# Masked cross-attention followed by a feed-forward layer with lookup-table weights

A Trainium2 kernel in raw Bass, and a series of changes to it. Each change is traced through the code, then its result is given.

The kernel runs 16 batches of masked cross-attention, then a gated SiLU feed-forward pass over the stored result. In each batch the tensor engine walks 16 steps of four tiles: scores for the row maxima five head blocks ahead, transposed scores, the value products, and jobs from `JOBS` that project q, k and v of the next batch, turn the maxima (T) or unpack weights by one-hot products (L0 to L7). Every job writes one of two `ps_j` slots, chosen by its index in the job order, and `before_job` waits until the job two places earlier has been read out. The vector engine reduces the maxima, empties q, k, v and T and builds `onehot`; the scalar engine does the exponentials, rounding and weight copies; the sync queue stacks operands, gathers outputs and reloads `idx_in`. Counting semaphores order the engines, with awaited values computed from the batch and the step.

## The inputs

The reference program's inputs, by name, type and shape:

~~~text
x: float32 [16, 256, 512]
ctx_2048: float32 [16, 256, 512]
mask_Bx1x2048_fk1: float32 [16, 1, 512]
L0_xattn_Wq: float32 [256, 256]
L0_xattn_bq: float32 [256]
L0_xattn_Wk: float32 [256, 256]
L0_xattn_bk: float32 [256]
L0_xattn_Wv: float32 [256, 256]
L0_xattn_bv: float32 [256]
L0_ffn_lut: float32 [16]
L0_ffn_gate_idx: int32 [1376, 512]
L0_ffn_up_idx: int32 [1376, 512]
L0_ffn_down_idx: int32 [512, 1376]
~~~

## The kernel

This version passes the check below. Parts that the changes do not touch are left out, as marked.

~~~python
from contextlib import ExitStack
import concourse.bass as bass
from concourse import mybir
ALU = mybir.AluOpType
ACT = mybir.ActivationFunctionType
X = mybir.AxisListType.X
F32 = mybir.dt.float32
F16 = mybir.dt.float16
BF16 = mybir.dt.bfloat16
I32 = mybir.dt.int32
U32 = mybir.dt.uint32
P = 128
B, C, T = 16, 256, 512
H, D = 16, 16
INTER, LUT = 1376, 16
KT = T // P
IT = -(-INTER // P)
ILAST = INTER - (IT - 1) * P
GATE0, UP0, DOWN0 = 0, KT * INTER, 2 * KT * INTER
WCOLS = DOWN0 + IT * T
WB = WCOLS // B
CH = WB // 4
NEG = 1.0e6
EPS = 1e-5
SLOTS = 6
QPART = (0, 0, 1, 0, 2, 1)
KPART = (0, 1, 0, 2, 0, 1)
MROW = SLOTS * D
XROW = MROW + SLOTS
SROWS = XROW + 2
DW = D + 1
GT = 512
GTT = GT // P
JOBS = {0: ["L0"], 1: ["L1"], 2: ["L2"], 3: ["T", "L3"], 4: ["q"], 5: ["k"], 6: ["v"], 7: ["T"],
        8: ["L4"], 9: ["L5"], 10: ["L6"], 11: ["T", "L7"], 12: ["q"], 13: ["k"], 14: ["v"], 15: ["T"]}
SBANKS = 3
STEPS = 16
ORDER = [(g, name) for g in range(STEPS) for name in JOBS[g]]
LAST_ORDER = [(g, name) for g, name in ORDER if name[0] == "L" or (name == "T" and g < 15)]
NJ = len(ORDER)
AHEAD = 5
FIRST = ["q", "k", "v", "q", "k", "v", "T"]
PER = {c: sum(name[0] == c for _, name in ORDER) for c in "LqkvT"}
def max_bank(m):
    return m % (4 * H) % SBANKS
def max_bank_before(m):
    return next(k for k in range(m - 1, -99, -1) if max_bank(k) == max_bank(m))
def wait(eng, sem, value):
    if not (isinstance(value, int) and value <= 0):
        eng.wait_ge(sem, value)
def settle(eng, sem):
    eng.sem_inc(sem, 1)
def batches(eng, body):
    body(0, 0)
    body(1, 1)
    with eng.Fori(1, B // 2 - 1) as pair:
        body(pair * 2, 0)
        body(pair * 2 + 1, 1)
    body(B - 2, 0, load=False)
    body(B - 1, 1, load=False, last=True)
def jobs_of(last):
    return LAST_ORDER if last else ORDER
def ordinal(b, k, last=False):
    order, back = (ORDER, b - 1) if k < 0 else (jobs_of(last), b)
    kind = order[k][1][0]
    here = sum(name[0] == kind for _, name in order[:k % len(order) + 1])
    return kind, FIRST.count(kind) + PER[kind] * back + here
def build(nc, x, ctx, mask, wq, bq, wk, bk, wv, bv, lut, idx, out):
    xmid = nc.dram_tensor("xmid", [B, C, T], F32, kind="Internal").ap()
    mask_rows = nc.dram_tensor("mask_rows", [B, 2, SLOTS, T], BF16, kind="Internal").ap()
    den_rows = nc.dram_tensor("den_rows", [2, H // 2, T], F32, kind="Internal").ap()
    with ExitStack() as keep:
        w_hi = keep.enter_context(nc.sbuf_tensor("w_hi", [P, WCOLS], F16))
        w_lo = keep.enter_context(nc.sbuf_tensor("w_lo", [P, WCOLS], F16))
        scales = keep.enter_context(nc.sbuf_tensor("scales", [P, 4], F32))
        ident16 = keep.enter_context(nc.sbuf_tensor("ident16", [P, P], F16))
# ... lines 77 to 81 left out
def attention(nc, st, x, ctx, mask, wq, bq, wk, bk, wv, bv, lut, idx, xmid, mask_rows, den_rows,
              w_hi, w_lo, scales, ident16):
    def sb(name, shape, dt=F32):
        return st.enter_context(nc.sbuf_tensor(name, shape, dt))
    def sem(name):
        return st.enter_context(nc.semaphore(name))
# ... lines 88 to 128 left out
    ps_s = st.enter_context(nc.psum_tensor("ps_s", [P, SBANKS, 512], F32))
    ps_t = st.enter_context(nc.psum_tensor("ps_t", [P, 2, 512], F32))
    ps_o = st.enter_context(nc.psum_tensor("ps_o", [P, 512], F32))
    ps_j = st.enter_context(nc.psum_tensor("ps_j", [P, 2, 512], F32))
# ... lines 133 to 159 left out
    job_done = sem("job_done")
    emptied = {"q": sem("q_out"), "k": sem("k_out"), "v": sem("v_out"), "T": sem("max_out"), "L": sem("w_out")}
    max_in = sem("max_in")
    hot_rdy = sem("hot_rdy")
# ... lines 164 to 173 left out
    NSTACK = 16 * (2 * SLOTS + 2)
    def jobs_through(b, k):
        return len(FIRST) + NJ * b + k + 1
    with nc.Block() as block:
        @block.sync
        def _(sp):
            def load_inputs(b, par):
                sp.dma_start(x_in[:], x[bass.ds(b, 1), :, :].rearrange("o (t p) f -> p (o t) f", p=P)).then_inc(inp, 16)
                sp.dma_start(c_in[:], ctx[bass.ds(b, 1), :, :].rearrange("o (t p) f -> p (o t) f", p=P)).then_inc(inp, 16)
                sp.dma_start(mb[:, par, :], mask[bass.ds(b, 1), 0, :].to_broadcast([P, T])).then_inc(inp, 16)
                with nc.allow_non_contiguous_dma("512 mask values, positions to the partitions"):
                    sp.dma_start(mcol[:, par, :], mask[bass.ds(b, 1), 0, :].rearrange("o (j p) -> p (o j)", p=P)
                                 ).then_inc(inp, 16)
            def stack(b, half, readers):
                sp.wait_ge(parts_rdy, b * 4 + 2 * half + 2)
                settle(sp, settled)
                wait(sp, t_done, readers)
                for slot in range(SLOTS):
                    for dst, src, part in ((qs, qp, QPART[slot]), (ks, kp, KPART[slot])):
                        sp.dma_start(dst[slot * D:(slot + 1) * D, half, :, :],
                                     src[:, part, :]).then_inc(stack_in[half], 16)
                for side, dst in ((0, qs), (1, ks)):
                    rows = mask_rows[bass.ds(b, 1), side, :, :].rearrange("o s t -> (o s) t")
                    sp.dma_start(dst[MROW:XROW, half, :, :],
                                 rows.unsqueeze(1).to_broadcast([SLOTS, 8, T])).then_inc(stack_in[half], 16)
            def gather(b, s):
                if isinstance(b, int) and 4 * b + s == 0:
                    return
                half, g2 = ((s - 1) % 4) // 2, (s - 1) % 2
                sp.wait_ge(o_rdy, b * 4 + s)
                settle(sp, settled)
                wait(sp, res_rdy, b * 2 + (-2, -1, -1, 0)[s])
                for i in range(4):
                    sp.dma_start(num[64 * g2 + 16 * i:64 * g2 + 16 * i + 16, half, :],
                                 o_sb[32 * i:32 * i + 16, g2, :]).then_inc(gathered[g2], 16)
                sp.dma_start(den[32 * g2:32 * g2 + 32, half, :], o_sb[D:P:32, g2, :]).then_inc(gathered[g2], 16)
            def max_rows(n, half, g2):
                sp.wait_ge(emptied["T"], n + 1)
                for part in range(2):
                    sp.dma_start(qs[XROW + part:XROW + part + 1, half, 4 * g2:4 * g2 + 4, :],
                                 mt[:, g2, part, :]).then_inc(max_in, 16)
# ... lines 215 to 223 left out
            for side in range(2):
                sp.wait_ge(mparts_rdy, side + 1)
                for slot in range(SLOTS):
                    part = (QPART, KPART)[side][slot]
                    src = o_sb[0:B, side, :] if part < 2 else xr[0:B, :]
                    at = part if part < 2 else side
                    sp.dma_start(mask_rows[:, side, slot, :],
                                 src.bitcast(BF16)[:, at * T:(at + 1) * T]).then_inc(mrow_out, 16)
            sp.wait_ge(mem_rdy, 1)
            sp.wait_ge(mrow_out, 2 * 16 * SLOTS)
            stack(0, 0, 0)
            sp.wait_ge(xn_rdy, 1)
            sp.wait_ge(cm_rdy, 1)
            load_inputs(1, 1)
            max_rows(0, 0, 0)
            def body(b, par, load=True, last=False):
                stack(b, 1, b * 64)
                gather(b, 0)
                max_rows(b * 4 + 1, 0, 1)
                gather(b, 1)
                max_rows(b * 4 + 2, 1, 0)
                if load:
                    sp.wait_ge(xn_rdy, b + 2)
                    settle(sp, settled)
                    sp.wait_ge(cm_rdy, b + 2)
                    settle(sp, settled)
                    sp.wait_ge(emptied["v"], b * 2 + 2)
                    settle(sp, settled)
                    load_inputs(b + 2, par)
                if not last:
                    sp.wait_ge(idx_used, b * 4 + 4)
                    settle(sp, settled)
                    sp.dma_start(idx_in[:], idx[:, bass.ds(b + 1, 1), :]).then_inc(idx_sem, 16)
                    stack(b + 1, 0, b * 64 + 32)
                gather(b, 2)
                max_rows(b * 4 + 3, 1, 1)
                gather(b, 3)
                if not last:
                    max_rows(b * 4 + 4, 0, 0)
            batches(sp, body)
            gather(B, 0)
        @block.gpsimd
        def _(pool):
            pool.memset(ident[:], 0.0).then_inc(ident_rdy, 1)
            pool.wait_ge(ident_rdy, 1)
            pool.affine_select(out=ident[:], in_=ident[:], compare_op=ALU.not_equal, fill=1.0, base=0,
                               pattern=[[-1, P]], channel_multiplier=1).then_inc(ident_rdy, 1)
            def mask_context(b, par, jobs):
                pool.wait_ge(inp, (b + 1) * 64)
                wait(pool, job_done, jobs)
                for t in range(2):
                    ins = pool.tensor_tensor(cm[:, t, :], c_in[:, t, :], mb[:, par, :], ALU.mult)
                ins.then_inc(cm_rdy, 1)
            def inv_std(b):
                pool.wait_ge(var_rdy, b + 1)
                pool.tensor_tensor(rstd[:], ve[:], mhalf[:], ALU.pow).then_inc(rstd_rdy, 1)
            pool.wait_ge(half_rdy, 1)
            mask_context(0, 0, 0)
            inv_std(0)
            def finish(b, half):
                u = b * 2 + half
                pool.wait_ge(rden_rdy, u + 1)
                settle(pool, settled)
                pool.dma_start(den_rows[half, :, :].rearrange("h (c t) -> (h c) t", t=64),
                               rden[:, half, :]).then_inc(bounce, 16)
                wait(pool, stored, u * 16)
                settle(pool, settled)
                pool.dma_start(xr[:], x[bass.ds(b, 1), half * P:(half + 1) * P, :]
# ... lines 292 to 306 left out
            def load_tm(b, par):
                m8 = mask[bass.ds(b, 1), 0, :].rearrange("o (c t) -> o c t", t=64)
                pool.dma_start(tm[:, par, :], m8.to_broadcast([8, 8, 64])).then_inc(tm_in, 16)
            def body(b, par, load=True, last=False):
                if not last:
                    mask_context(b + 1, 1 - par, jobs_through(b, -1))
                    inv_std(b + 1)
                load_tm(b, par)
                if not (isinstance(b, int) and b == 0):
                    finish(b - 1, 1)
                finish(b, 0)
# ... lines 318 to 322 left out
        def _(act):
            def round_part(b, half, which, part):
                parts = (qp, kp)[which]
                if part == 0:
                    act.wait_ge(emptied["qk"[which]], b * 2 + (half + 1))
                    if half == 0:
                        wait(act, stack_in[1], b * NSTACK)
                    else:
                        act.wait_ge(stack_in[0], (b + 1) * NSTACK)
                else:
                    act.wait_ge(rest_rdy, b * 4 + (2 * half + which + 1))
                act.activation(parts[:, part, :], (full, rest)[part][:], ACT.Copy).then_inc(rounded, 1)
            def take_out(n, p2, before):
                act.wait_ge(pv_done, n * 4 + 4)
                wait(act, gathered[p2], before * GATHER)
                act.activation(o_sb[:, p2, :], ps_o[:], ACT.Copy).then_inc(o_rdy, 1)
            for half in range(2):
# ... lines 340 to 342 left out
            def body(b, par, load=True, last=False):
                order = jobs_of(last)
                for g in range(STEPS):
                    for i in range(4):
                        m = 4 * g + i
                        act.wait_ge(t_done, b * 64 + (m + 1))
                        if i == 0:
                            wait(act, pv_done, b * 16 + (g - 1))
                        act.activation(probs[:, g % 2, i, :], ps_t[:, m % 2, :], ACT.Exp,
                                       scale=0.25).then_inc(exp_done, 1)
                        for gk, name in order:
                            if gk == g - 1 and name in "qk" and i % 2 == 0:
                                round_part(b + 1, g // 8, "qk".index(name), i // 2)
                    s = g // 4
                    p2, before = (s - 1) % 2, b * 2 + (-1, 0, 0, 1)[s]
                    if not (isinstance(b, int) and b == 0 and s == 0):
                        if g % 4 == 0:
                            take_out(b * 4 + (s - 1), p2, before)
                    for k, (gk, name) in enumerate(order):
                        if gk == g and name[0] == "L":
                            c, part = int(name[1]) // 2, int(name[1]) % 2
                            act.wait_ge(job_done, jobs_through(b, k))
                            w = (w_hi, w_lo)[part]
                            act.activation(w[:, bass.ds(b * WB + c * CH, CH)], ps_j[:, k % 2, 0:CH],
                                           ACT.Copy).then_inc(emptied["L"], 1)
            act.wait_ge(mem_rdy, 1)
            act.wait_ge(mrow_out, 2 * 16 * SLOTS)
# ... lines 370 to 372 left out
        def _(dve):
            class Chain:
                base, per, b, k = 0, 0, 0, 0
            def link(ins):
                Chain.k += 1
                ins.then_inc(dv, 1)
                dve.wait_ge(dv, Chain.b * Chain.per + (Chain.base + Chain.k))
            dve.memset(mhalf[:], -0.5).then_inc(half_rdy, 1)
            def norm_stats(b):
                dve.wait_ge(inp, (b + 1) * 64)
                for t in range(2):
                    ins = dve.bn_stats(stats[:, t, :], x_in[:, t, :])
                link(ins)
                settle(dve, settled)
                for t in range(2):
                    ins = dve.bn_aggr(mv[:, t, :], stats[:, t, :])
                link(ins)
                dve.tensor_scalar(ve[:], mv[:, :, 1], EPS, None, ALU.add).then_inc(var_rdy, 1)
            def normalise(b, jobs):
                dve.wait_ge(rstd_rdy, b + 1)
                wait(dve, job_done, jobs)
                for t in range(2):
                    ins = dve.tensor_scalar(xn[:, t, :], x_in[:, t, :], mv[:, t, 0:1], rstd[:, t:t + 1],
                                            ALU.subtract, ALU.mult)
                ins.then_inc(xn_rdy, 1)
            def cut(parts, stage, cuts):
                if stage == 1:
                    dve.wait_ge(rounded, cuts * 2 + 1)
                    dve.tensor_tensor(rest[:], full[:], parts[:, 0, :], ALU.subtract).then_inc(rest_rdy, 1)
                if stage == 3:
                    dve.wait_ge(rounded, cuts * 2 + 2)
                    dve.tensor_tensor(parts[:, 2, :], rest[:], parts[:, 1, :], ALU.subtract
                                      ).then_inc(parts_rdy, 1)
            def take_q(b, par, half, job, slot):
                dve.wait_ge(job_done, job)
                dve.scalar_tensor_tensor(out=full[:], in0=ps_j[:, slot, :], scalar=b_sb[:, half:half + 1],
                                         in1=mb[:, par, :], op0=ALU.add, op1=ALU.mult).then_inc(emptied["q"], 1)
            def take_k(b, par, half, job, slot):
                dve.wait_ge(job_done, job)
                dve.scalar_tensor_tensor(out=full[:], in0=mb[:, par, :], scalar=b_sb[:, 2 + half:3 + half],
                                         in1=ps_j[:, slot, :], op0=ALU.mult, op1=ALU.add
                                         ).then_inc(emptied["k"], 1)
            def take_v(b, par, half, job, slot, j):
                if j == 0:
                    dve.wait_ge(job_done, job)
                    wait(dve, pv_done, (b - 1) * 16)
                ins = dve.scalar_tensor_tensor(
                    out=vt[:, par, half, j, :, 0:D],
                    in0=bv_b[:, half * P:(half + 1) * P].rearrange("p (h d) -> p h d", d=D),
                    scalar=mcol[:, par, j:j + 1],
                    in1=ps_j[:, slot, j * P:(j + 1) * P].rearrange("p (h d) -> p h d", d=D),
                    op0=ALU.mult, op1=ALU.add)
                if j == 3:
                    ins.then_inc(emptied["v"], 1)
            def take_max(n, g2, job, slot):
                dve.wait_ge(job_done, job)
                wait(dve, max_in, (n - 1) * 32)
                link(dve.tensor_scalar(mt[:, g2, 0, :], ps_j[0:16, slot, 0:P], -1.0, None, ALU.mult))
                dve.scalar_tensor_tensor(out=mt[:, g2, 1, :], in0=ps_j[0:16, slot, 0:P], scalar=-1.0,
                                         in1=mt[:, g2, 0, :], op0=ALU.mult, op1=ALU.subtract
                                         ).then_inc(emptied["T"], 1)
            def maxima(b, hb, i):
                m = 4 * hb + i
                dve.wait_ge(s_done, b * 64 + (m + 1))
                col = 4 * (hb % 4) + i
                dve.tensor_reduce(mx[:, (hb // 4) % 2, col:col + 1], ps_s[:, max_bank(m), :], X,
                                  ALU.max).then_inc(mx_done, 1)
            def hot(b, c, job, quarter):
                if quarter == 0:
                    dve.wait_ge(idx_sem, (b + 1) * 16)
                    wait(dve, hot_rdy, b * 4 + c)
                    wait(dve, job_done, job)
                    dve.tensor_copy(idxf[:], idx_in[:, c * CH:(c + 1) * CH]).then_inc(idx_used, 1)
                    dve.wait_ge(idx_used, b * 4 + (c + 1))
                for j in range(4 * quarter, 4 * quarter + 4):
                    ins = dve.tensor_scalar(onehot[:, c % 2, j, :], idxf[:], float(j), None, ALU.is_equal)
                if quarter == 3:
                    ins.then_inc(hot_rdy, 1)
            def masked_inverse(b, par, half):
                u = b * 2 + half
                for p2 in range(2):
                    dve.wait_ge(gathered[p2], (u + 1) * GATHER)
                dve.wait_ge(tm_in, (b + 1) * 16)
                link(dve.reciprocal(rden[:, half, :], den[:, half, :]))
                wait(dve, bounce, (u - 1) * 16)
                dve.tensor_tensor(rden[:, half, :], rden[:, half, :], tm[:, par, :], ALU.mult
                                  ).then_inc(rden_rdy, 1)
# ... lines 460 to 489 left out
            for side in range(2):
                if side == 0:
                    link(dve.tensor_copy(mres, mrow))
                else:
                    link(dve.tensor_scalar(mres, mrow, -1.0, 4.0 * NEG, ALU.add, ALU.mult))
                mpart = o_sb[0:B, side, :].bitcast(BF16).rearrange("p (s t) -> p s t", t=T)
# ... lines 496 to 504 left out
            for half in range(2):
# ... lines 506 to 511 left out
                for j in range(4):
                    take_v(0, 0, half, 3 * half + 3, (3 * half + 3) % 2, j)
                if half == 0:
                    prepare_table()
            for h in range(AHEAD):
                for i in range(4):
                    maxima(0, h, i)
                if h == 3:
                    take_max(0, 0, 7, 1)
            for quarter in range(4):
                hot(0, 0, 0, quarter)
            Chain.base, Chain.per, Chain.k = Chain.k, LINKS, 0
            def body(b, par, load=True, last=False):
                order = jobs_of(last)
                Chain.b, Chain.k = b, 0
                last_of = {name: jobs_through(b, k) for k, (_, name) in enumerate(order)}
                for g in range(STEPS):
                    hb = g + AHEAD
                    for i in range(4):
                        if hb < H or not last:
                            maxima(b, hb, i)
                        for k, (gk, name) in enumerate(order):
                            if gk == g and name == "T" and i == 0:
                                take_max(b * 4 + (g // 4 + 1), (g // 4 + 1) % 2, jobs_through(b, k), k % 2)
                            if gk == g - 1 and name == "q":
                                cut(qp, i, b * 4 + (4 + 2 * (g // 8)))
                            if gk == g - 1 and name == "k":
                                cut(kp, i, b * 4 + (5 + 2 * (g // 8)))
                            if gk == g - 1 and name == "v":
                                take_v(b + 1, 1 - par, g // 8, jobs_through(b, k), k % 2, i)
                        if g == 0:
                            hot(b, 1, jobs_through(b, -1), i)
                        if g == 2:
                            hot(b, 2, last_of["L1"], i)
                        if g == 4:
                            hot(b, 3, last_of["L3"], i)
                        if g == 10 and not last:
                            hot(b + 1, 0, last_of["L5"], i)
                    for k, (gk, name) in enumerate(order):
                        if gk != g:
                            continue
                        job, half = jobs_through(b, k), g // 8
                        if name == "q":
                            take_q(b + 1, 1 - par, half, job, k % 2)
                        if name == "k":
                            take_k(b + 1, 1 - par, half, job, k % 2)
                    if g == 0 and not last:
                        norm_stats(b + 1)
                    if g == 2 and not last:
                        normalise(b + 1, jobs_through(b, -1))
                    if g == 8 and not (isinstance(b, int) and b == 0):
                        masked_inverse(b - 1, 1 - par, 1)
                    if g == 15:
                        masked_inverse(b, par, 0)
                if isinstance(b, int) and b == 0:
                    Chain.base -= LINKS - Chain.k
            batches(dve, body)
            Chain.base, Chain.b = Chain.base + LINKS * (B - 1) + Chain.k, 0
            Chain.k = 0
            masked_inverse(B - 1, 1, 1)
        @block.tensor
        def _(pe):
            def job_matmuls(b, name, g, slot):
                todo = []
                half = g // 8
                cols = slice(half * P, (half + 1) * P)
                if name in "qk":
                    w, src = (wq_sb, xn) if name == "q" else (wk_sb, cm)
                    for t in range(2):
                        todo.append((ps_j[:, slot, :], w[:, t, cols], src[:, t, :], t == 0, t == 1))
                if name == "v":
                    for j in range(4):
                        for t in range(2):
                            todo.append((ps_j[:, slot, j * P:(j + 1) * P], cm[:, t, j * P:(j + 1) * P],
                                         wv_sb[:, t, cols], t == 0, t == 1))
                if name[0] == "L":
                    c, part = int(name[1]) // 2, int(name[1]) % 2
                    for j in range(LUT):
                        todo.append((ps_j[:, slot, 0:CH], diag[:, part, j, :], onehot[:, c % 2, j, :],
                                     j == 0, j == LUT - 1))
                return todo
            def run(todo, count):
                for _ in range(min(count, len(todo))):
                    dst, lhs, rhs, start, stop = todo.pop(0)
                    ins = pe.matmul(dst, lhs, rhs, start=start, stop=stop)
                    if not todo:
                        ins.then_inc(job_done, 1)
            def scores_for_max(b, hb, i):
                half, h = (hb // 8) % 2, hb % 8
                m = 4 * hb + i
                wait(pe, mx_done, b * 64 + (max_bank_before(m) + 1))
                pe.matmul(ps_s[:, max_bank(m), :], qs[0:XROW, half, h, i * P:(i + 1) * P],
                          ks[0:XROW, half, h, :], start=True, stop=True).then_inc(s_done, 1)
            def turn_max(n2, slot):
                pe.transpose(ps_j[0:16, slot, 0:P], mx[:, n2, :], ident[:]).then_inc(job_done, 1)
            def before_job(b, k, last, name):
                kind, through = ordinal(b, k - 2, last)
                pe.wait_ge(emptied[kind], through)
                if name == "q":
                    pe.wait_ge(xn_rdy, b + 2)
                if name in "kv":
                    pe.wait_ge(cm_rdy, b + 2)
                if name[0] == "L":
                    pe.wait_ge(hot_rdy, b * 4 + (int(name[1]) // 2 + 1))
            def values(b, par, g):
                s, j = g // 4, g % 4
                half, h0 = s // 2, 4 * (s % 2)
                pe.wait_ge(exp_done, b * 64 + (4 * g + 4))
                if j == 0:
                    wait(pe, o_rdy, b * 4 + s)
                if g % 8 == 0:
                    pe.wait_ge(emptied["v"], b * 2 + (half + 1))
                for i in range(4):
                    ins = pe.matmul(ps_o[32 * i:32 * i + DW, :], vt[:, par, half, j, h0 + i, :],
                                    probs[:, g % 2, i, :], start=(j == 0), stop=(j == 3))
                ins.then_inc(pv_done, 1)
            pe.wait_ge(const_in, 16 * 6)
            pe.wait_ge(xn_rdy, 1)
            pe.wait_ge(cm_rdy, 1)
            for i, name in enumerate(FIRST[:6]):
                if i >= 2:
                    pe.wait_ge(emptied[FIRST[i - 2]], FIRST[:i - 1].count(FIRST[i - 2]))
                run(job_matmuls(0, name, 8 * (i // 3), (i + 1) % 2), 99)
            pe.wait_ge(mem_rdy, 1)
            pe.wait_ge(diag_rdy, 1)
            pe.wait_ge(stack_in[0], NSTACK)
            for h in range(AHEAD):
                for i in range(4):
                    scores_for_max(0, h, i)
                if h == 3:
                    pe.wait_ge(mx_done, 16)
                    pe.wait_ge(emptied["k"], 2)
                    turn_max(0, 1)
            def body(b, par, load=True, last=False):
                order = jobs_of(last)
                for g in range(STEPS):
                    s, j = g // 4, g % 4
                    half, h0 = s // 2, 4 * (s % 2)
                    hb = g + AHEAD
                    more = hb < H or not last
                    if hb == 8:
                        pe.wait_ge(stack_in[1], (b + 1) * NSTACK)
                    if hb == 16 and more:
                        pe.wait_ge(stack_in[0], (b + 2) * NSTACK)
                    todo, mine = [], [(k, name) for k, (gk, name) in enumerate(order) if gk == g]
                    first = 1 if len(mine) > 1 else 0
                    for i in range(4):
                        m = 4 * g + i
                        if more and j == 0:
                            scores_for_max(b, hb, i)
                        if j == 0 and i == 0:
                            pe.wait_ge(max_in, (b * 4 + (s + 1)) * 32)
                        wait(pe, exp_done, b * 64 + (m - 1))
                        pe.matmul(ps_t[:, m % 2, :], ks[0:SROWS, half, h0 + i, j * P:(j + 1) * P],
                                  qs[0:SROWS, half, h0 + i, :], start=True, stop=True).then_inc(t_done, 1)
                        if more and j > 0:
                            scores_for_max(b, hb, i)
                        for k, name in mine:
                            if name == "T":
                                if i == 0:
                                    before_job(b, k, last, name)
                                    pe.wait_ge(mx_done, (b * 4 + (s + 2)) * 16)
                                    turn_max((s + 1) % 2, k % 2)
                            elif i >= first:
                                if i == first:
                                    before_job(b, k, last, name)
                                    todo = job_matmuls(b, name, g, k % 2)
                                    total = len(todo)
                                share = lambda q: q * total // (4 - first)
                                run(todo, share(i + 1 - first) - share(i - first))
                        if i == 0:
                            if g > 0:
                                values(b, par, g - 1)
                            elif not (isinstance(b, int) and b == 0):
                                values(b - 1, 1 - par, STEPS - 1)
            batches(pe, body)
            values(B - 1, 1, STEPS - 1)
GATHER = 16 * 5
LINKS = 2 + 4 + 2
def ffn(nc, st, xmid, out, w_hi, w_lo, scales, ident16):
    def sb(name, shape, dt=F32):
        return st.enter_context(nc.sbuf_tensor(name, shape, dt))
    def sem(name):
        return st.enter_context(nc.semaphore(name))
    NG = B * C // GT
# ... lines 697 to 709 left out
    ps_g = st.enter_context(nc.psum_tensor("ps_g", [P, 2, 512], F32))
    ps_u = st.enter_context(nc.psum_tensor("ps_u", [P, 2, 512], F32))
    ps_d = st.enter_context(nc.psum_tensor("ps_d", [P, 2, 512], F32))
    ps_x = st.enter_context(nc.psum_tensor("ps_x", [P, 2, 1024], F16))
# ... lines 714 to 731 left out
    def width(i):
        return P if i < IT - 1 else ILAST
    def groups(eng, body):
        body(0, 0)
        body(1, 1)
        with eng.Fori(1, NG // 2 - 1) as pair:
            body(pair * 2, 0)
            body(pair * 2 + 1, 1)
        body(NG - 2, 0)
        body(NG - 1, 1, last=True)
    per_group = GT // C
    rows = lambda a, n: a[bass.ds(n * per_group, per_group), :, :].rearrange("b (t p) f -> p (b t) f", p=P)
    with nc.Block() as block:
        @block.sync
        def _(sp):
            sp.dma_start(xg[:, 0, :, :], rows(xmid, 0)).then_inc(x_sem, 16)
            def body(n, par, last=False):
                if not last:
                    wait(sp, res_rdy, n * GTT)
                    settle(sp, settled)
                    sp.wait_ge(xs_rdy, (n + 1) * GTT)
# ... lines 753 to 764 left out
        def _(pool):
            pool.memset(mhalf[:], -0.5).then_inc(half_rdy, 1)
            pool.wait_ge(half_rdy, 1)
            def inv_std(n):
                pool.wait_ge(var_rdy, n + 1)
                pool.tensor_tensor(rstd[:], ve[:], mhalf[:], ALU.pow).then_inc(rstd_rdy, 1)
            inv_std(0)
            def body(n, par, last=False):
                if not last:
                    inv_std(n + 1)
            groups(pool, body)
        @block.scalar
        def _(act):
            def take_turned(n, par):
                for t in range(GTT):
                    act.wait_ge(turned, n * GTT + (t + 1))
                    act.activation(xt[:, par, :, :, t * P:(t + 1) * P],
                                   ps_x[:, t % 2, :].rearrange("p (a k t) -> p a k t", a=2, k=KT),
                                   ACT.Copy).then_inc(xt_rdy, 1)
            take_turned(0, 0)
            def body(n, par, last=False):
                for i in range(IT):
                    w = width(i)
                    act.wait_ge(gate_done, n * IT + (i + 1))
                    wait(act, h_rdy, n * IT + (i - 1))
                    act.activation(sil[0:w, i % 2, :], ps_g[0:w, i % 2, :], ACT.Silu,
                                   scale=scales[0:w, 0:1]).then_inc(sil_rdy, 1)
                if not last:
                    take_turned(n + 1, 1 - par)
            groups(act, body)
        @block.vector
        def _(dve):
            def norm(n, par):
                dve.wait_ge(x_sem, (n + 1) * 16)
                for t in range(GTT):
                    ins = dve.bn_stats(stats[:, t, :], xg[:, par, t, :])
                ins.then_inc(fdv, 1)
                dve.wait_ge(fdv, n * 2 + 1)
                settle(dve, settled)
                for t in range(GTT):
                    ins = dve.bn_aggr(mv[:, t, :], stats[:, t, :])
                ins.then_inc(fdv, 1)
                dve.wait_ge(fdv, n * 2 + 2)
                dve.tensor_scalar(ve[:], mv[:, :, 1], EPS, 2.0 ** -22, ALU.add, ALU.mult).then_inc(var_rdy, 1)
            def parts(n, par):
                dve.wait_ge(rstd_rdy, n + 1)
                wait(dve, turned, n * GTT)
                for t in range(GTT):
                    dve.tensor_scalar(xs[:, t % 2, :], xg[:, par, t, :], mv[:, t, 0:1], rstd[:, t:t + 1],
                                      ALU.subtract, ALU.mult).then_inc(xs_rdy, 1)
                    dve.wait_ge(xs_rdy, n * GTT + (t + 1))
                    dve.tensor_copy(xh[:, t, 0, :], xs[:, t % 2, :]).then_inc(xh_rdy, 1)
                    dve.wait_ge(xh_rdy, (n * GTT + t) * 2 + 1)
                    dve.tensor_tensor(xh[:, t, 1, :], xs[:, t % 2, :], xh[:, t, 0, :], ALU.subtract
                                      ).then_inc(xh_rdy, 1)
            norm(0, 0)
            parts(0, 0)
            def body(n, par, last=False):
                for i in range(IT):
# ... lines 824 to 826 left out
                    if i == 0:
                        wait(dve, down_done, n * GTT)
                    dve.scalar_tensor_tensor(out=hf[0:w, i % 2, :], in0=sil[0:w, i % 2, :],
                                             scalar=scales[0:w, 1:2], in1=ps_u[0:w, i % 2, :],
# ... lines 831 to 834 left out
                    dve.tensor_tensor(ht[0:w, i, 1, :], hf[0:w, i % 2, :], ht[0:w, i, 0, :], ALU.subtract
                                      ).then_inc(ht_rdy, 1)
                    if i == 6 and not last:
                        norm(n + 1, 1 - par)
                    if i == 7 and not last:
                        parts(n + 1, 1 - par)
                for t in range(GTT):
                    dve.wait_ge(down_done, n * GTT + (t + 1))
                    wait(dve, stored[t % 2], (n * 2 + t // 2) * 16)
                    dve.scalar_tensor_tensor(out=res[:, t % 2, :], in0=ps_d[:, t % 2, :],
                                             scalar=scales[:, 2:3], in1=xg[:, par, t, :],
# ... lines 846 to 848 left out
        def _(pe):
            def turn(n, par):
                for t in range(GTT):
                    pe.wait_ge(xh_rdy, (n * GTT + (t + 1)) * 2)
                    wait(pe, xt_rdy, n * GTT + (t - 1))
                    for part in range(2):
                        for k in range(KT):
                            c = (part * KT + k) * P
                            ins = pe.transpose(ps_x[:, t % 2, c:c + P], xh[:, t, part, k * P:(k + 1) * P],
                                               ident16[:])
                    ins.then_inc(turned, 1)
            turn(0, 0)
            def body(n, par, last=False):
                pe.wait_ge(xt_rdy, (n + 1) * GTT)
                for i in range(IT):
                    w = width(i)
                    for base, ps, done, free in ((GATE0, ps_g, gate_done, sil_rdy), (UP0, ps_u, up_done, h_rdy)):
                        wait(pe, free, n * IT + (i - 1))
                        for k in range(KT):
                            c = base + k * INTER + i * P
# ... lines 869 to 876 left out
                for t in range(GTT):
                    wait(pe, res_rdy, n * GTT + (t - 1))
                    for i in range(IT):
                        w = width(i)
# ... lines 881 to 887 left out
def kernel(x, ctx_2048, mask_Bx1x2048_fk1, L0_xattn_Wq, L0_xattn_bq, L0_xattn_Wk, L0_xattn_bk, L0_xattn_Wv,
# ... lines 889 to 894 left out
    def tiles(i):
        t = a(i).T
        pad = -t.shape[0] % P
        t = np.pad(t, ((0, pad), (0, 0)))
        return t.reshape(-1, P, t.shape[1]).transpose(1, 0, 2).reshape(P, -1)
    def by_row(v):
        v = a(v)
        return v.reshape(2, H // 2, D, -1).transpose(0, 2, 1, 3).reshape(v.shape)
# ... lines 903 to 911 left out
    args = [nc.dram_tensor(n, v.shape, mybir.dt.from_np(v.dtype), kind="ExternalInput").ap()
            for n, v in arrays.items()]
    out = nc.dram_tensor("out", [B, C, T], F32, kind="ExternalOutput").ap()
# ... lines 915 to 918 left out
~~~

## The check

Each version is built for the chip and then run in the instruction-level simulator with its race detector on. The run must end, and the outputs must be finite and agree with the reference within bounds. A version can fail by a data race (a PSUM bank conflict among them), a semaphore race, a deadlock, NaN or inf, wrong values, a read of memory that it has not written, or a refusal by the build. The simulator fills memory that was never written with NaN and refuses most reads of bytes that still belong to an earlier tile.

## Change 1, to the kernel above

~~~diff
--- before.py
+++ after.py
@@ -31,8 +31,8 @@
 DW = D + 1
 GT = 512
 GTT = GT // P
-JOBS = {0: ["L0"], 1: ["L1"], 2: ["L2"], 3: ["T", "L3"], 4: ["q"], 5: ["k"], 6: ["v"], 7: ["T"],
-        8: ["L4"], 9: ["L5"], 10: ["L6"], 11: ["T", "L7"], 12: ["q"], 13: ["k"], 14: ["v"], 15: ["T"]}
+JOBS = {0: ["L0"], 1: ["L1"], 2: [], 3: ["T", "L2"], 4: ["q"], 5: ["k"], 6: ["v"], 7: ["T", "L3"],
+        8: ["L4"], 9: ["L5"], 10: [], 11: ["T", "L6"], 12: ["q"], 13: ["k"], 14: ["v"], 15: ["T", "L7"]}
 SBANKS = 3
 STEPS = 16
 ORDER = [(g, name) for g in range(STEPS) for name in JOBS[g]]
@@ -251,11 +251,12 @@
                     settle(sp, settled)
                     load_inputs(b + 2, par)
                 if not last:
+                    stack(b + 1, 0, b * 64 + 32)
+                gather(b, 2)
+                if not last:
                     sp.wait_ge(idx_used, b * 4 + 4)
                     settle(sp, settled)
                     sp.dma_start(idx_in[:], idx[:, bass.ds(b + 1, 1), :]).then_inc(idx_sem, 16)
-                    stack(b + 1, 0, b * 64 + 32)
-                gather(b, 2)
                 max_rows(b * 4 + 3, 1, 1)
                 gather(b, 3)
                 if not last:
@@ -543,9 +544,9 @@
                             hot(b, 1, jobs_through(b, -1), i)
                         if g == 2:
                             hot(b, 2, last_of["L1"], i)
-                        if g == 4:
+                        if g == 8:
                             hot(b, 3, last_of["L3"], i)
-                        if g == 10 and not last:
+                        if g == 12 and not last:
                             hot(b + 1, 0, last_of["L5"], i)
                     for k, (gk, name) in enumerate(order):
                         if gk != g:
@@ -606,7 +607,7 @@
                 pe.transpose(ps_j[0:16, slot, 0:P], mx[:, n2, :], ident[:]).then_inc(job_done, 1)
             def before_job(b, k, last, name):
                 kind, through = ordinal(b, k - 2, last)
-                pe.wait_ge(emptied[kind], through)
+                wait(pe, emptied[kind], through)
                 if name == "q":
                     pe.wait_ge(xn_rdy, b + 2)
                 if name in "kv":
~~~

The change moves L2, L3, L6 and L7 to later steps, shifts two `hot` calls, reloads `idx_in` after `gather(b, 2)`, and calls `wait` in `before_job`. Two things are to be checked: whether `emptied["v"]` can reach the value L3 awaits at `i == 1` of step 7 without further scores from the tensor engine, and whether `onehot` is rewritten only after its last reader.

In the new table v is job 6 and L3 is job 8, so `before_job` makes L3 await `emptied["v"]` >= 2b + 3. In batch 0 that is 3, and the count stands at 2. Step 7 has `hb` 12 and `j` 3. The tensor engine issues scores m = 48 at `i == 0` and m = 49 at `i == 1`, so `s_done` reaches 50, and it then stops at L3.

The vector engine makes one `take_v` call after each `maxima(b, hb, i)`, and only the call with `j == 3` increments `emptied["v"]`. Ahead of it stands the maximum for `i == 2`, which awaits `s_done` >= 51. Score m = 50 lies behind L3's wait. The vector engine holds at 50 of 51, the tensor engine at 2 of 3, and neither can move.

The second half of `onehot` is read by L2 and L3, and `hot(b, 3, last_of["L3"], i)` awaits L3; the first half is rewritten by `hot(b, 2)` after L1 and by `hot(b + 1, 0)` after L5. That order holds. L7 in step 15 has the same circle, but step 7 of batch 0 comes first.

Verdict: it deadlocks.

Result: the version deadlocked.

~~~text
DeadlockException: Deadlock detected!
simulate(): machine quiescent with 13 timeline(s) still parked — deadlock:
  Core 0: DVE waits for PE, PE waits for DVE.
  The program has branches, so an instruction said to be still to come may never run.
  Core 0: DVE is stuck at I-3124 (TensorReduce, kernel.py:439): s_done (Sem123) is 50 and must be >= 51. PE I-5474 (Matmult, kernel.py:604) would add 1, but comes 7 instructions after I-5465, where PE is stuck; 333 more instructions would add to it.
  Core 0: PE is stuck at I-5465 (EventSemaphore, just before kernel.py:597): v_out (Sem131) is 2 and must be >= 3. DVE I-3128 (TensorScalarPtr, kernel.py:420) would add 1, but comes 3 instructions after I-3124, where DVE is stuck; 9 mo
~~~

## Change 2, to the kernel above

~~~diff
--- before.py
+++ after.py
@@ -251,11 +251,12 @@
                     settle(sp, settled)
                     load_inputs(b + 2, par)
                 if not last:
+                    stack(b + 1, 0, b * 64 + 32)
+                gather(b, 2)
+                if not last:
                     sp.wait_ge(idx_used, b * 4 + 4)
                     settle(sp, settled)
                     sp.dma_start(idx_in[:], idx[:, bass.ds(b + 1, 1), :]).then_inc(idx_sem, 16)
-                    stack(b + 1, 0, b * 64 + 32)
-                gather(b, 2)
                 max_rows(b * 4 + 3, 1, 1)
                 gather(b, 3)
                 if not last:
@@ -537,8 +538,9 @@
                                 cut(qp, i, b * 4 + (4 + 2 * (g // 8)))
                             if gk == g - 1 and name == "k":
                                 cut(kp, i, b * 4 + (5 + 2 * (g // 8)))
-                            if gk == g - 1 and name == "v":
-                                take_v(b + 1, 1 - par, g // 8, jobs_through(b, k), k % 2, i)
+                            if gk == g - 1 and name == "v" and i < 2:
+                                for j in (2 * i, 2 * i + 1):
+                                    take_v(b + 1, 1 - par, g // 8, jobs_through(b, k), k % 2, j)
                         if g == 0:
                             hot(b, 1, jobs_through(b, -1), i)
                         if g == 2:
@@ -606,7 +608,7 @@
                 pe.transpose(ps_j[0:16, slot, 0:P], mx[:, n2, :], ident[:]).then_inc(job_done, 1)
             def before_job(b, k, last, name):
                 kind, through = ordinal(b, k - 2, last)
-                pe.wait_ge(emptied[kind], through)
+                wait(pe, emptied[kind], through)
                 if name == "q":
                     pe.wait_ge(xn_rdy, b + 2)
                 if name in "kv":
~~~

The change reloads `idx_in` after `stack` and `gather(b, 2)`, runs `take_v` as two pairs at `i` 0 and 1, and calls `wait` in `before_job`. Two things are to be checked: whether `idx_sem` can reach the value `hot(b + 1, 0)` awaits at step 10 without a cycle of waits, and whether `emptied["v"]` still rises only after all four blocks are read.

The `idx_in` load now stands behind `stack(b + 1, 0, b * 64 + 32)` and `gather(b, 2)`. The stack awaits `parts_rdy` >= 4b + 6, reached by the `kp` cut in step 6, and `t_done` >= 64b + 32, reached in step 7. The gather awaits `o_rdy` >= 4b + 2, which `take_out` gives in step 8, and `res_rdy` >= 2b - 1, the value that `gather(b, 1)` has already awaited. `idx_used` reaches 4b + 4 in step 4. None of this needs the vector engine beyond step 8, so the load goes out while step 10 waits for `idx_sem` at (b + 2) * 16, and no circle forms.

Blocks 0 and 1 of `ps_j` are read at `i == 0`, blocks 2 and 3 at `i == 1`. The increment is still under `if j == 3:`, on the last of the four reads. The Trainium skill's page on PSUM states that VectorE's queue is strict FIFO, so the three earlier reads precede it. It fires once per v job. `wait` skips nothing, because jobs 0 and 1 await 2b + 2 and 4b + 1.

Verdict: it passes the check.

Result: the version passed the check.

## Change 3, on top of change 2

~~~diff
--- before.py
+++ after.py
@@ -31,8 +31,8 @@
 DW = D + 1
 GT = 512
 GTT = GT // P
-JOBS = {0: ["L0"], 1: ["L1"], 2: ["L2"], 3: ["T", "L3"], 4: ["q"], 5: ["k"], 6: ["v"], 7: ["T"],
-        8: ["L4"], 9: ["L5"], 10: ["L6"], 11: ["T", "L7"], 12: ["q"], 13: ["k"], 14: ["v"], 15: ["T"]}
+JOBS = {0: ["L0"], 1: ["L1"], 2: [], 3: ["T", "L2"], 4: ["q"], 5: ["k"], 6: ["v"], 7: ["T", "L3"],
+        8: ["L4"], 9: ["L5"], 10: [], 11: ["T", "L6"], 12: ["q"], 13: ["k"], 14: ["v"], 15: ["T", "L7"]}
 SBANKS = 3
 STEPS = 16
 ORDER = [(g, name) for g in range(STEPS) for name in JOBS[g]]
@@ -656,7 +656,7 @@
                     if hb == 16 and more:
                         pe.wait_ge(stack_in[0], (b + 2) * NSTACK)
                     todo, mine = [], [(k, name) for k, (gk, name) in enumerate(order) if gk == g]
-                    first = 1 if len(mine) > 1 else 0
+                    first = (2 if g % 8 == 7 else 1) if len(mine) > 1 else 0
                     for i in range(4):
                         m = 4 * g + i
                         if more and j == 0:
~~~

The change moves L2, L3, L6 and L7 to later steps and starts the second job of steps 7 and 15 at `i == 2`. Two things are to be checked: whether L3's `emptied["v"]` wait at step 7 can be met by `take_v`, and whether the `job_done` count that `hot(b, 3)` awaits at step 4 can be reached while the vector engine waits there.

L3 is job 8 and awaits job 6, v, through `emptied["v"]` >= 2b + 3. In step 7 it now asks at `i == 2`, after scores m = 48, 49 and 50. The `take_v` pairs follow the maxima of m = 48 and 49, which need `s_done` of only 49 and 50, and the second pair holds `j == 3`. That wait could be met.

`hot(b, 3, last_of["L3"], i)` still stands in step 4. In batch 0 it awaits `job_done` >= 7 + 8 + 1 = 16, counted by the last matmul of L3 in step 7. At `i == 0` the vector engine has done the maximum of m = 36, so `mx_done` is 37, and it waits there.

The tensor engine finishes step 4, whose last score, m = 39, needs 37. In step 5 score m = 40 shares its bank with m = 37 and needs `mx_done` >= 38. The maximum of m = 37 comes at `i == 1` of step 4, behind the `job_done` wait. The vector engine needs step 7, the tensor engine is held in step 5, and the circle is closed.

Verdict: it deadlocks.

Result: the version deadlocked.

~~~text
DeadlockException: Deadlock detected!
simulate(): machine quiescent with 19 timeline(s) still parked — deadlock:
  core 0 I-1163: parked on SemWait { wait: SyncWait { sync_type: semaphore, id: 129, ant_name: Some("q_out"), wait_mode: sem_ge_imm, wait_value: Some(3), wait_reg: None }, receive_overhead_ns: 4 }
  core 0 I-133: parked on SemWait { wait: SyncWait { sync_type: semaphore, id: 132, ant_name: Some("max_out"), wait_mode: sem_ge_imm, wait_value: Some(3), wait_reg: None }, receive_overhead_ns: 0 }
  core 0 I-3080: parked on SemWait { wait: SyncWait { sync_type: semaphore, id: 128, ant_name: Some("job_done"), wait_mode: sem_ge_imm, wait_value: Some(16), wait_reg: None }, receive_overhead_ns: 7 }
[cut]
~~~

## Change 4, on top of change 2

~~~diff
--- before.py
+++ after.py
@@ -31,8 +31,8 @@
 DW = D + 1
 GT = 512
 GTT = GT // P
-JOBS = {0: ["L0"], 1: ["L1"], 2: ["L2"], 3: ["T", "L3"], 4: ["q"], 5: ["k"], 6: ["v"], 7: ["T"],
-        8: ["L4"], 9: ["L5"], 10: ["L6"], 11: ["T", "L7"], 12: ["q"], 13: ["k"], 14: ["v"], 15: ["T"]}
+JOBS = {0: ["L0"], 1: ["L1"], 2: [], 3: ["T", "L2"], 4: ["q"], 5: ["k"], 6: ["v"], 7: ["T", "L3"],
+        8: ["L4"], 9: ["L5"], 10: [], 11: ["T", "L6"], 12: ["q"], 13: ["k"], 14: ["v"], 15: ["T", "L7"]}
 SBANKS = 3
 STEPS = 16
 ORDER = [(g, name) for g in range(STEPS) for name in JOBS[g]]
@@ -257,6 +257,8 @@
                     sp.wait_ge(idx_used, b * 4 + 4)
                     settle(sp, settled)
                     sp.dma_start(idx_in[:], idx[:, bass.ds(b + 1, 1), :]).then_inc(idx_sem, 16)
+                    stack(b + 1, 0, b * 64 + 32)
+                gather(b, 2)
                 max_rows(b * 4 + 3, 1, 1)
                 gather(b, 3)
                 if not last:
@@ -545,9 +547,9 @@
                             hot(b, 1, jobs_through(b, -1), i)
                         if g == 2:
                             hot(b, 2, last_of["L1"], i)
-                        if g == 4:
+                        if g == 8:
                             hot(b, 3, last_of["L3"], i)
-                        if g == 10 and not last:
+                        if g == 12 and not last:
                             hot(b + 1, 0, last_of["L5"], i)
                     for k, (gk, name) in enumerate(order):
                         if gk != g:
@@ -656,7 +658,7 @@
                     if hb == 16 and more:
                         pe.wait_ge(stack_in[0], (b + 2) * NSTACK)
                     todo, mine = [], [(k, name) for k, (gk, name) in enumerate(order) if gk == g]
-                    first = 1 if len(mine) > 1 else 0
+                    first = (2 if g % 8 == 7 else 1) if len(mine) > 1 else 0
                     for i in range(4):
                         m = 4 * g + i
                         if more and j == 0:
~~~

The change moves L2, L3, L6 and L7 and two `hot` calls later, sets `first` to 2 in steps 7 and 15, and adds `stack(b + 1, 0)` and `gather(b, 2)` calls after the `idx_in` load. Two things are to be checked: whether `emptied["v"]` can release L3 at step 7, and whether each batch's increments of `stack_in[0]` and `gathered` match the awaited `NSTACK` and `GATHER` multiples.

L3, job 8, awaits `emptied["v"]` >= 2b + 3 at `i == 2` of step 7. By then scores m = 48, 49 and 50 are issued, and the `take_v` pair with `j == 3` follows the maximum of m = 49. This wait is released.

The opening `stack(0, 0, 0)` adds `NSTACK`, 224, to `stack_in[0]`. Each body that is not the last now calls `stack(b + 1, 0, b * 64 + 32)` twice. In batch 0 the first call's first copy writes `qs` rows 0 to 15 of half 0 and moves the count from 224 to 240. The second call writes the same rows. Its waits, `parts_rdy` >= 6 and `t_done` >= 32, already hold, and the lines between await only `o_rdy` and `idx_used`, as `wait` skips `res_rdy` at -1. None of these follows from the first copy landing. The Trainium skill's DMA page says that a shared queue does not order two writes; only the completion semaphore does. The two writes of `qs` race.

The counts are wrong too: 672 after batch 0 already meets batch 1's wait, and `gathered[1]` gets 160 where 80 are due. Those faults come after this first race.

Verdict: it fails with a data race.

Result: the version failed with a data race.

~~~text
RaceCondition: Single-core race (core 0)
WRITE(qs) without proper synchronization with prior op WRITE(qs) that updates stack_in0 to 240, but this WRITE only waited on stack_in0 >= 224. Both are SDMA packets (numbered per (queue, engine) ring, over the whole run, in the order their producers registered them): prior is packets on HWDGE queue of SP (qSPDynamicHW) engines 0,1,2,3,4,5,6,7,8,9,10,11,12,13,14,15 (#72 on engine 0); current is packets on HWDGE queue of SP (qSPDynamicHW) engines 0,1,2,3,4,5,6,7,8,9,10,11,12,13,14,15 (#92 on engine 0): same ring (engine 0), but no packet from #72 up to (not including) #92 carries DMB or WB, and [cut]
[cut]
~~~

## Change 5, on top of change 2

~~~diff
--- before.py
+++ after.py
@@ -31,8 +31,8 @@
 DW = D + 1
 GT = 512
 GTT = GT // P
-JOBS = {0: ["L0"], 1: ["L1"], 2: ["L2"], 3: ["T", "L3"], 4: ["q"], 5: ["k"], 6: ["v"], 7: ["T"],
-        8: ["L4"], 9: ["L5"], 10: ["L6"], 11: ["T", "L7"], 12: ["q"], 13: ["k"], 14: ["v"], 15: ["T"]}
+JOBS = {0: ["L0"], 1: ["L1"], 2: [], 3: ["T", "L2"], 4: ["q"], 5: ["k"], 6: ["v"], 7: ["T", "L3"],
+        8: ["L4"], 9: ["L5"], 10: [], 11: ["T", "L6"], 12: ["q"], 13: ["k"], 14: ["v"], 15: ["T", "L7"]}
 SBANKS = 3
 STEPS = 16
 ORDER = [(g, name) for g in range(STEPS) for name in JOBS[g]]
@@ -545,9 +545,9 @@
                             hot(b, 1, jobs_through(b, -1), i)
                         if g == 2:
                             hot(b, 2, last_of["L1"], i)
-                        if g == 4:
+                        if g == 8:
                             hot(b, 3, last_of["L3"], i)
-                        if g == 10 and not last:
+                        if g == 12 and not last:
                             hot(b + 1, 0, last_of["L5"], i)
                     for k, (gk, name) in enumerate(order):
                         if gk != g:
@@ -608,7 +608,7 @@
                 pe.transpose(ps_j[0:16, slot, 0:P], mx[:, n2, :], ident[:]).then_inc(job_done, 1)
             def before_job(b, k, last, name):
                 kind, through = ordinal(b, k - 2, last)
-                wait(pe, emptied[kind], through)
+                pe.wait_ge(emptied[kind], through)
                 if name == "q":
                     pe.wait_ge(xn_rdy, b + 2)
                 if name in "kv":
@@ -656,7 +656,7 @@
                     if hb == 16 and more:
                         pe.wait_ge(stack_in[0], (b + 2) * NSTACK)
                     todo, mine = [], [(k, name) for k, (gk, name) in enumerate(order) if gk == g]
-                    first = 1 if len(mine) > 1 else 0
+                    first = (2 if g % 8 == 7 else 1) if len(mine) > 1 else 0
                     for i in range(4):
                         m = 4 * g + i
                         if more and j == 0:
~~~

The change moves L2, L3, L6 and L7 and two `hot` calls to later steps, sets `first` to 2 in steps 7 and 15, and calls `pe.wait_ge` directly in `before_job`. Two things are to be checked: whether `before_job` still guards both `ps_j` slots in batch 0, where L1's awaited count is 0, and whether `emptied["v"]` can release L3 at `i == 2`.

For job 0, `ORDER[-2]` is T of step 15, so L0 awaits 4b + 1, which is 1 in batch 0. For job 1, `ORDER[-1]` is L7, so L1 awaits 8b, which is 0 there and holds for any count. Slot 1 was last written by `turn_max(0, 1)`; its reader, `take_max(0, 0, 7, 1)`, raises `emptied["T"]` to 1, which L0 awaited earlier on the same engine. Slot 0 held the second v job. Its `take_v` reads precede all maxima on the vector engine, and `pe.wait_ge(mx_done, 16)` stands before L0. Both slots are free. In later batches 8b is L7's own copy out of slot 1.

L3, job 8, awaits `emptied["v"]` >= 2b + 3 at `i == 2` of step 7. Scores m = 48, 49 and 50 are issued by then. The `take_v` pair with `j == 3` follows the maximum of m = 49, needing `s_done` of 64b + 50. L7 awaits 2b + 4 the same way in step 15, with m = 80 and 81 already issued. `hot(b, 3, last_of["L3"], i)` stands in step 8, after L3.

Verdict: it passes the check.

Result: the version passed the check.

## Change 6, on top of change 5

~~~diff
--- before.py
+++ after.py
@@ -608,7 +608,7 @@
                 pe.transpose(ps_j[0:16, slot, 0:P], mx[:, n2, :], ident[:]).then_inc(job_done, 1)
             def before_job(b, k, last, name):
                 kind, through = ordinal(b, k - 2, last)
-                pe.wait_ge(emptied[kind], through)
+                wait(pe, emptied[kind], through)
                 if name == "q":
                     pe.wait_ge(xn_rdy, b + 2)
                 if name in "kv":
@@ -656,7 +656,7 @@
                     if hb == 16 and more:
                         pe.wait_ge(stack_in[0], (b + 2) * NSTACK)
                     todo, mine = [], [(k, name) for k, (gk, name) in enumerate(order) if gk == g]
-                    first = (2 if g % 8 == 7 else 1) if len(mine) > 1 else 0
+                    first = 1 if len(mine) > 1 else 0
                     for i in range(4):
                         m = 4 * g + i
                         if more and j == 0:
~~~

The change starts the second job of steps 7 and 15 at `i == 1` instead of `i == 2`, and calls `wait` in place of `pe.wait_ge` in `before_job`. Two things are to be checked: whether `take_v` can raise `emptied["v"]` from only the scores issued before L3's wait at `i == 1`, and whether `ps_j` slot 1 is free for L1 in batch 0.

In step 7 `j` is 3, so `scores_for_max(b, hb, i)` precedes the jobs of the same `i`. When L3 stops at `i == 1` for `emptied["v"]` >= 2b + 3, scores m = 48 and 49 are out and `s_done` can reach 64b + 50. The vector engine takes the maximum of m = 48, then v blocks 0 and 1, then T, whose `turn_max` was issued at `i == 0`. The maximum of m = 49 needs exactly 64b + 50; blocks 2 and 3 follow, and `j == 3` increments. Nothing before that increment asks for m = 50. In step 15 scores m = 80 and 81 serve L7's 2b + 4 likewise. L3's 16 matmuls split 5, 5 and 6 over the three remaining `i`, so `job_done` is raised within the step.

In batch 0, L1 awaits 8 * 0 = 0 L jobs, and `wait` skips an int that is not positive. Slot 1 was last written by `turn_max(0, 1)` and read by `take_max(0, 0, 7, 1)`. L0 awaits `emptied["T"]` >= 1 earlier in the tensor engine's stream, so that read is over before L1 writes.

Verdict: it passes the check.

Result: the version passed the check.

## Change 7, on top of change 5

~~~diff
--- before.py
+++ after.py
@@ -31,8 +31,8 @@
 DW = D + 1
 GT = 512
 GTT = GT // P
-JOBS = {0: ["L0"], 1: ["L1"], 2: [], 3: ["T", "L2"], 4: ["q"], 5: ["k"], 6: ["v"], 7: ["T", "L3"],
-        8: ["L4"], 9: ["L5"], 10: [], 11: ["T", "L6"], 12: ["q"], 13: ["k"], 14: ["v"], 15: ["T", "L7"]}
+JOBS = {0: ["L0"], 1: ["L1"], 2: ["L2"], 3: ["T", "L3"], 4: ["q"], 5: ["k"], 6: ["v"], 7: ["T"],
+        8: ["L4"], 9: ["L5"], 10: ["L6"], 11: ["T", "L7"], 12: ["q"], 13: ["k"], 14: ["v"], 15: ["T"]}
 SBANKS = 3
 STEPS = 16
 ORDER = [(g, name) for g in range(STEPS) for name in JOBS[g]]
@@ -608,7 +608,7 @@
                 pe.transpose(ps_j[0:16, slot, 0:P], mx[:, n2, :], ident[:]).then_inc(job_done, 1)
             def before_job(b, k, last, name):
                 kind, through = ordinal(b, k - 2, last)
-                pe.wait_ge(emptied[kind], through)
+                wait(pe, emptied[kind], through)
                 if name == "q":
                     pe.wait_ge(xn_rdy, b + 2)
                 if name in "kv":
~~~

The change restores the kernel's first `JOBS` table and calls `wait` in `before_job`, keeping the later `hot` calls at steps 8 and 12. Two things are to be checked: whether `hot(b, 3)` at step 8 can raise `hot_rdy` for L6 at step 10 without a cycle of waits, and whether `idx_in` is reloaded after `hot(b, 3)` reads it and before `hot(b + 1, 0)` does.

L6 in step 10 awaits `hot_rdy` >= 4b + 4, raised by `hot(b, 3, last_of["L3"], i)` at `i == 3` of step 8. That call awaits `hot_rdy` of 4b + 3 from step 2 and the `job_done` of L3, which is back in step 3. The maxima around it need `s_done` up to 64b + 56, all issued in step 8. L4 and L5, in steps 8 and 9, need `hot_rdy` of only 4b + 3, and the slots they reuse, of v and T, are emptied in step 7. The tensor engine therefore supplies step 8 before it can stop at L6, and no circle exists.

The copy of `idx_in` in `hot(b, 3, last_of["L3"], i)` raises `idx_used` to 4b + 4, and the sync queue awaits that value before it reloads the buffer. Just ahead of it are the stack, met by steps 6 and 7, and `gather(b, 2)`, met by step 8 and by the `res_rdy` value `gather(b, 1)` awaited. The next batch's first `hot` call, in step 12, awaits `idx_sem` at (b + 2) * 16, which this load's full 16 reaches.

Verdict: it passes the check.

Result: the version passed the check.
